# A change to a kernel

A Trainium2 kernel in raw Bass. Each change is traced through the code before it is run; then its result is given, and at the end why.

## The inputs

The reference program's inputs, by name, type and shape:

~~~text
L0_attn_x: float32 [16, 512, 128]
L0_attn_basis: float32 [128, 128]
L0_attn_q_coeffs: float32 [32, 128]
L0_attn_k_coeffs: float32 [32, 128]
L0_attn_v_coeffs: float32 [32, 128]
L0_attn_o_coeffs: float32 [32, 128]
L0_attn_decay_logit: float32 []
L0_attn_out_scale: float32 []
L0_ffn_router_w: float32 [128, 4]
L0_ffn_router_b: float32 [4]
L0_ffn_load_balancer: float32 [4]
L0_ffn_sw_w1: float32 [128, 512]
L0_ffn_sw_w3: float32 [128, 512]
L0_ffn_sw_w2: float32 [512, 128]
L0_ffn_me_eq_w: float32 [128, 128]
L0_ffn_me_eq_b: float32 [128]
L0_ffn_me_wv: float32 [128, 128]
L0_ffn_me_bv: float32 [128]
L0_ffn_me_wo: float32 [128, 128]
L0_ffn_me_bo: float32 [128]
L0_ffn_me_c1w: float32 [128, 256]
L0_ffn_me_c1b: float32 [256]
L0_ffn_me_c2w: float32 [256, 128]
L0_ffn_me_c2b: float32 [128]
L0_ffn_ce_syn_w: float32 [128, 128]
L0_ffn_ce_syn_b: float32 [128]
L0_ffn_ce_wv: float32 [128, 128]
L0_ffn_ce_bv: float32 [128]
L0_ffn_ce_wo: float32 [128, 128]
L0_ffn_ce_bo: float32 [128]
L0_ffn_ce_n1g: float32 [128]
L0_ffn_ce_n1b: float32 [128]
L0_ffn_ce_f1w: float32 [128, 256]
L0_ffn_ce_f1b: float32 [256]
L0_ffn_ce_f2w: float32 [256, 128]
L0_ffn_ce_f2b: float32 [128]
L0_ffn_ce_n2g: float32 [128]
L0_ffn_ce_n2b: float32 [128]
L0_ffn_ce_gen_w: float32 [128, 128]
L0_ffn_ce_gen_b: float32 [128]
L0_ffn_ml_w1: float32 [128, 512]
L0_ffn_ml_b1: float32 [512]
L0_ffn_ml_w2: float32 [512, 128]
L0_ffn_ml_b2: float32 [128]
~~~

## The kernel

This version passes the check below. Parts that the changes do not touch are left out, as marked.

~~~python
from contextlib import ExitStack
import concourse.bass as bass
from concourse import mybir
F32 = mybir.dt.float32
F32R = mybir.dt.float32r
I32 = mybir.dt.int32
ALU = mybir.AluOpType
ACT = mybir.ActivationFunctionType
AX = mybir.AxisListType
P = 128
GROUPS = 16
T = 512
NT = T // P
PAIRS = GROUPS // 2
C = 32
E = 4
I = 512
EPS = 1e-5
DMA_INC = 16
LOADS = [
    [("ce_x0", P + 1), ("ce_wv", P), ("ce_wo", P)],
    [("basisT", P), ("qkT", 4 * C), ("vcT", C), ("ocT", C), ("router", E)],
# ... lines 23 to 27 left out
COL, LOAD_OF, SPAN = {}, {}, []
# ... lines 29 to 31 left out
    for _name, _width in _load:
# ... lines 33 to 36 left out
WCOLS = _at
VECS = ["me_bv", "me_bo", "me_c1b0", "me_c1b1", "ce_bv", "ce_bo", "n1g", "n1b", "f1b0", "f1b1", "f2b",
        "n2g", "n2b", "ml_b10", "ml_b11", "ml_b12", "ml_b13", "ml_b2"]
ROWS = {"gen_b": (0, P), "router_b": (P, E), "balancer": (P + E, E), "decay_logit": (P + 2 * E, 1),
        "out_scale": (P + 2 * E + 1, 1), "me_c2b": (P + 2 * E + 2, P)}
RCOLS = 2 * (P + E + 1)
SPLIT, _at = {}, 0
for _name, _width in (("w1", I), ("w3", I), ("ml", I), ("f1", 2 * P), ("f2", 2 * P), ("w2", I), ("me", 2 * P), ("qk", 4 * C)):
    SPLIT[_name] = _at
    _at += _width
SCOLS = _at
WEIGHT_SPLITS = [(SPLIT["w1"], "sw_w1", 2 * I), (SPLIT["ml"], "ml_w1", I + 2 * P), (SPLIT["f2"], "f2w", 2 * P + I)]
FIRST_SPLITS = 2
EX_BANK = {3: 0, 0: 1, 2: 1, 1: 0}
LOGW = P + E
TOKW = LOGW + 2 * C
B = 32
BEHIND = NT - 1
SWAPS = P // B
ZEROTH = BEHIND * P - 1
DIAGONALS = ZEROTH + 1 + 2 * P
UNITS = ["tok0", "tok1", "tok2", "tok3", "a0", "b0", "c0", "c1", "c2", "c3", "st", "sc",
         "a1", "b1", "f1_0", "f1_1", "a2", "b2", "a3", "b3", "e3", "f2", "m0", "m1"]
NU = len(UNITS)
BANKS = 4
assert 2 * NU % BANKS == 0
class Group:
    def __init__(self, pair, off):
        self.pair, self.off = pair, off
        self.par = off % 2
    def next(self):
        return Group(self.pair, self.off + 1)
    def prev(self):
        return Group(self.pair, self.off - 1)
    def count(self, per, n):
        return self.pair * (2 * per) + (self.off * per + n)
    def half(self, per, n):
        return self.pair * per + (self.off // 2 * per + n)
    def index(self):
        return self.pair * 2 + self.off
    def bank(self, unit):
        return (NU * self.off + UNITS.index(unit)) % BANKS
    def uses_before(self, unit):
        return self.pair * (2 * NU // BANKS) + (NU * self.off + UNITS.index(unit)) // BANKS
def two_more(g):
    return not (isinstance(g.pair, int) and g.pair == PAIRS - 1)
def wait(eng, sem, value):
    if not isinstance(value, int) or value > 0:
        eng.wait_ge(sem, value)
def build(nc: bass.Bass, x: bass.AP, weights: bass.AP, vecs: bass.AP, rows: bass.AP, out: bass.AP):
    with ExitStack() as ctx:
        def sb(name, shape, dt=F32):
            return ctx.enter_context(nc.sbuf_tensor(name, shape, dt))
        def sem(name):
            return ctx.enter_context(nc.semaphore(name))
        W = sb("W", [P, WCOLS])
        VEC = sb("VEC", [P, len(VECS)])
        ROW = sb("ROW", [P, RCOLS])
        WH = sb("WH", [P, SCOLS], F32R)
        WL = sb("WL", [P, SCOLS], F32R)
        TH = sb("TH", [P, TOKW], F32R)
        TL = sb("TL", [P, TOKW], F32R)
        tokb = sb("tokb", [P, P + E])
        ident = sb("ident", [P, P])
# ... lines 101 to 103 left out
        gen_bias = sb("gen_bias", [P, P])
        earlier = sb("earlier", [P, E, E])
        minus1 = sb("minus1", [P, NT])
        eps4 = sb("eps4", [P, NT])
        nhalf = sb("nhalf", [P, NT])
        mask = sb("mask", [P, P])
        reach = sb("reach", [BEHIND * C, BEHIND * P])
        depth = sb("depth", [P, 2])
        scaled = sb("scaled", [P, I])
        table_pick = sb("table_pick", [P, 1])
        decay = sb("decay", [P, 1])
        falling = sb("falling", [1, DIAGONALS])
        X = [sb(f"X{k}", [P, NT, P]) for k in range(2)]
        OUT = [sb(f"OUT{k}", [P, NT, P]) for k in range(2)]
        xn = sb("xn", [P, NT, P])
        xb = sb("xb", [P, NT, P])
        xh = [sb(f"xh{k}", [P, T], F32R) for k in range(2)]
        xl = [sb(f"xl{k}", [P, T], F32R) for k in range(2)]
        kv = sb("kv", [P, NT, 2 * C])
        kd = sb("kd", [P, BEHIND, C])
        qd = sb("qd", [BEHIND * C, BEHIND * P])
        state = sb("state", [BEHIND * C, C])
        foundh, foundl = (sb(name, [NT * C, P], F32R) for name in ("foundh", "foundl"))
        pl = sb("pl", [P, NT, P + E])
        n1 = sb("n1", [P, NT, P])
        Q = sb("Q", [3 * C, T], F32R)
        K = sb("K", [3 * C, T], F32R)
# ... lines 131 to 161 left out
        pr = sb("pr", [P, NT, P])
        e2 = sb("e2", [P, NT, P])
        gate = sb("gate", [P, 4, T])
        S = [ctx.enter_context(nc.psum_tensor(f"S{b}", [P, T], F32)) for b in range(BANKS)]
        TR = ctx.enter_context(nc.psum_tensor("TR", [P, T], F32))
        EX = [ctx.enter_context(nc.psum_tensor(f"EX{b}", [P, NT, P], F32)) for b in range(2)]
        ATT = ctx.enter_context(nc.psum_tensor("ATT", [P, NT, P], F32))
        LAST1 = [EX[EX_BANK[0]][:, 0, :], EX[EX_BANK[3]][:, 0, :], ATT[:, 0, :], S[0][:, 0:P]]
        qk_bank = ATT[:, :, :].rearrange("p t n -> p (t n)")
        turning = [nc.dram_tensor(f"turning{n}", (P, NT, P), F32, kind="Internal").ap() for n in range(2)]
# ... lines 172 to 176 left out
        fold_high = sem("fold_high")
# ... lines 178 to 180 left out
        mask_loaded = sem("mask_loaded")
# ... lines 182 to 198 left out
        x_kept = sem("x_kept")
        e3_kept = sem("e3_kept")
        x_high = sem("x_high")
        x_split = sem("x_split")
        qk_ready = sem("qk_ready")
        qk_high = sem("qk_high")
        qk_split = sem("qk_split")
        kv_taken = sem("kv_taken")
        kd_ready = sem("kd_ready")
        qd_ready = sem("qd_ready")
        found_ready = sem("found_ready")
        found_taken = sem("found_taken")
        found_low = sem("found_low")
# ... lines 212 to 237 left out
        u_read = sem("u_read")
# ... lines 239 to 243 left out
        def w(name, first=0, width=None):
            at, full = COL[name]
            return W[:, at + first:at + first + (full if width is None else width)]
        def vec(name):
            n = VECS.index(name)
            return VEC[:, n:n + 1]
        def row(name):
            at, width = ROWS[name]
            return ROW[:, at:at + width]
        ALL = [S[0], S[1], S[2], S[3], EX[0], EX[1], ATT]
        flat = [b[:, :] if len(b.shape) == 2 else b[:, :, :].rearrange("p t n -> p (t n)") for b in ALL]
        FIRST = ["ce1", "oT", "qkv", "ce", "ce_b"]
        MM = FIRST + ["me1", "gen", "me2", "gen_b", "me", "me_b"]
        TAKEN = [name for name in MM if name not in ("ce1", "oT")]
        SETUP_EX = {"me1": 1, "gen": 0, "me2": 1, "gen_b": 0, "me": 1, "me_b": 1}
        bank_of = [n % len(ALL) if n < len(FIRST) else ALL.index(EX[SETUP_EX[MM[n]]]) for n in range(len(MM))]
        def prod(name, rows_=P, cols=P):
            if name == "me_b":
                return flat[bank_of[MM.index("me")]][:, 2 * P:2 * P + 2]
            return flat[bank_of[MM.index(name)]][0:rows_, 0:cols]
        block = ctx.enter_context(nc.Block())
        def turns(eng, turn, tail):
            turn(Group(0, 0), True, False)
            turn(Group(0, 1), False, False)
            with eng.Fori(1, PAIRS - 1) as i:
                turn(Group(i, 0), False, False)
                turn(Group(i, 1), False, False)
            turn(Group(PAIRS - 1, 0), False, False)
            turn(Group(PAIRS - 1, 1), False, True)
            tail(Group(PAIRS - 1, 1))
        @block.sync
        def _(sp):
            def load_x(g):
                sp.dma_start(X[g.par][:, :, :], x[g.index()].rearrange("(t p) h -> p t h", p=P)) \
                    .then_inc(x_loaded[g.par], DMA_INC)
            load_x(Group(0, 0))
            for n, (a, b) in enumerate(SPAN):
                sp.dma_start(W[:, a:b], weights[:, a:b]).then_inc(w_loaded[n], DMA_INC)
            load_x(Group(0, 1))
            for name in ("gen_b", "me_c2b"):
                at, width = ROWS[name]
                sp.dma_start(row(name), rows[0:1, at:at + width].broadcast_to([P, width])) \
                    .then_inc(bias_rows_loaded, DMA_INC)
            sp.wait_ge(decay_step, DECAY_STEPS)
            diagonals = falling[:, :]
            source, start = diagonals.tensor, diagonals.offset + ZEROTH
            sp.dma_start(depth[:, :], bass.AP(source, start, [diagonals.ap[0], [-1, P], [1, 2]])) \
                .then_inc(depth_loaded, DMA_INC)
            sp.dma_start(mask[:, :], bass.AP(source, start + 1, [diagonals.ap[0], [-1, P], [1, P]])) \
                .then_inc(mask_loaded, DMA_INC)
            for n in range(BEHIND):
                sp.dma_start(reach[n * C:(n + 1) * C, :], bass.AP(source, start - (P - 1) - n * P,
                                                                  [diagonals.ap[0], [0, C], [1, BEHIND * P]])) \
                    .then_inc(mask_loaded, DMA_INC)
            def swap(g, dst, src, way, kept, done):
                sp.dma_start(way, src[:, :, :]).then_inc(kept, DMA_INC)
                sp.wait_ge(kept, g.count(DMA_INC, DMA_INC))
                for j in range(SWAPS):
                    sp.dma_start(dst[j * B:(j + 1) * B, :, :].rearrange("p t (i q) -> p t i q", q=B),
                                 bass.AP(way.tensor, way.offset + j * B, [[T, B], [P, NT], [B * T, P // B], [1, B]])) \
                        .then_inc(done, DMA_INC)
            def swap_x(g):
                sp.wait_ge(x_normed, g.count(NT, NT))
                swap(g.prev(), xb, xn, turning[0], x_kept, x_swapped)
            def swap_e3(g):
                b = g.bank("e3")
                sp.wait_ge(released[b], g.uses_before("e3") + 1)
                swap(g, e3b, e3T, turning[1], e3_kept, e3_swapped)
            def store(g):
                sp.wait_ge(out_ready, g.count(1, 1))
                sp.dma_start(out[g.index()].rearrange("(t p) h -> p t h", p=P), OUT[g.par][:, :, :]) \
                    .then_inc(out_stored[g.par], DMA_INC)
            def turn(g, first, last):
                if not first:
                    swap_e3(g.prev())
                if not last:
                    swap_x(g.next())
                if two_more(g):
                    sp.wait_ge(att_added, g.count(1, 1))
                    load_x(Group(g.pair, g.off + 2))
                if not first:
                    store(g.prev())
            def last_store(g):
                half = NT // 2
                for n in range(2):
                    sp.wait_ge(last_mixed, (n + 1) * half)
                    sp.dma_start(out[g.index()].rearrange("(t p) h -> p t h", p=P)[:, n * half:(n + 1) * half, :],
                                 OUT[g.par][:, n * half:(n + 1) * half, :]).then_inc(out_stored[g.par], DMA_INC)
            turns(sp, turn, last_store)
            for k in range(2):
                sp.wait_ge(out_stored[k], DMA_INC * (PAIRS + k))
        @block.gpsimd
        def _(pool):
            steps = [0]
            def const(ins):
                steps[0] += 1
                ins.then_inc(pool_const, 1)
                pool.wait_ge(pool_const, steps[0])
# ... lines 342 to 352 left out
            def root(k):
                pool.tensor_tensor(veps[k][:, :], mv[k][:, :, 1], eps4[:, :], ALU.add)
                pool.tensor_tensor(negmean[k][:, :], mv[k][:, :, 0], minus1[:, :], ALU.mult)
                pool.drain()
                return pool.tensor_tensor(rstd[k][:, :], veps[k][:, :], nhalf[:, :], ALU.pow)
            def norm(k, src, dst, done):
                root(k)
                pool.drain()
                for t in range(NT):
                    pool.tensor_scalar(dst[:, t, :], src[:, t, 0:P], negmean[k][:, t:t + 1], rstd[k][:, t:t + 1],
                                       ALU.add, ALU.mult).then_inc(done, 1)
            def norm_x(g):
                pool.wait_ge(x_stats, g.count(1, 1))
                norm("x", X[g.par], xn, x_normed)
            pool.wait_ge(x_stats, 1)
            root("x").then_inc(first_root, 1)
            def low_weights(splits):
                for n in splits:
                    first_col, name, width = WEIGHT_SPLITS[n]
                    pool.wait_ge(split_high, n + 1)
                    src = w(name, 0, width)
                    cols = slice(first_col, first_col + width)
                    pool.tensor_tensor(WL[:, cols], src, WH[:, cols], ALU.subtract).then_inc(split_low, 1)
# ... lines 376 to 395 left out
            def root_u(g):
                pool.wait_ge(u_stats, g.count(1, 1))
                pool.tensor_tensor(veps["u"][:, :], mv["u"][:, :, 1], eps4[:, :], ALU.add)
                pool.drain()
                pool.tensor_tensor(rstd["u"][:, :], veps["u"][:, :], nhalf[:, :], ALU.pow).then_inc(u_rstd, 1)
            turns(pool, turn, root_u)
        @block.scalar
        def _(act):
            small = slice(P, P + 2 * E + 2)
            act.dma_start(ROW[:, small], rows[0:1, small].broadcast_to([P, 2 * E + 2])).then_inc(row_loaded, DMA_INC)
            act.dma_start(VEC[:, :], vecs).then_inc(vec_loaded, DMA_INC)
            act.wait_ge(row_loaded, DMA_INC)
            act.activation(table_pick[:, :], row("decay_logit"), ACT.Gelu)
            act.activation(decay[:, :], row("decay_logit"), ACT.Tanh, scale=0.5).then_inc(decay_tanh, 1)
            def take_x(g):
                act.wait_ge(x_turned, g.count(1, 1))
                act.copy(xh[g.par][:, :], TR[:, :]).then_inc(x_high, 1)
            def high_weights(n):
                first_col, name, width = WEIGHT_SPLITS[n]
                act.wait_ge(w_loaded[LOAD_OF[name]], DMA_INC)
                src = w(name, 0, width)
                act.copy(WH[:, first_col:first_col + width], src).then_inc(split_high, 1)
            act.wait_ge(vec_loaded, DMA_INC)
            act.wait_ge(w_loaded[LOAD_OF["ce_x0"]], DMA_INC)
            act.activation(bcast[:, 2, :], w("ce_x0", P, 1).broadcast_to([P, P]), ACT.Identity, bias=vec("ce_bo")) \
                .then_inc(ce_linked, 1)
            act.wait_ge(setup_mm, MM.index("ce1") + 1)
            act.copy(ce_x1[:, :], prod("ce1")).then_inc(ce_linked, 1)
            act.activation(bcast[:, 0, :], prod("ce1", cols=P + 1)[:, P:P + 1].broadcast_to([P, P]), ACT.Identity,
                           bias=vec("ce_bv")).then_inc(ce_linked, 1)
            act.wait_ge(setup_mm, MM.index("oT") + 1)
            act.mul(oT[:, :], prod("oT", C), row("out_scale")[0:C]).then_inc(setup_act, 1)
            act.copy(TH[:, P:LOGW], w("router")).then_inc(setup_act, 1)
            act.wait_ge(setup_mm, MM.index("ce") + 1)
            qkv = prod("qkv", cols=5 * C)
            at = SPLIT["qk"]
            act.copy(WH[:, at:at + 2 * C], qkv[:, 0:2 * C])
            act.copy(WH[:, at + 2 * C:at + 4 * C], qkv[:, C:3 * C])
            act.copy(TH[:, LOGW:TOKW], qkv[:, 3 * C:5 * C]).then_inc(fold_high, 1)
            act.copy(TH[:, 0:P], prod("ce")).then_inc(fold_high, 1)
            high_weights(0)
            act.wait_ge(pool_const, POOL_CONSTS)
            act.wait_ge(setup_act, 1)
            for t in range(NT):
                act.copy(back[t * C:(t + 1) * C, t * P:(t + 1) * P], oT[:, :]).then_inc(back_laid, 1)
            take_x(Group(0, 0))
            act.wait_ge(back_laid, NT)
            act.copy(backh[:, :], back[:, :]).then_inc(back_high, 1)
            high_weights(1)
            act.wait_ge(w_loaded[LOAD_OF["gen_w"]], DMA_INC)
            act.mul(gen_s[:, :], w("gen_w"), vec("n2g")).then_inc(setup_act, 1)
            act.copy(bcast[:, 1, :], vec("n2b").broadcast_to([P, P])).then_inc(setup_act, 1)
            def turn(g, first, last):
                def unit(name):
                    act.wait_ge(unit_ready, g.count(NU, UNITS.index(name) + 1))
                    return S[g.bank(name)], released[g.bank(name)]
                def half_gate(j):
                    a, _ = unit(f"a{j}")
                    act.activation(th[:, j, :], a[:, :], ACT.Tanh, scale=0.5).then_inc(th_ready, 1)
                for t in range(NT):
                    tok, _ = unit(f"tok{t}")
                    act.copy(kv[:, t, :], tok[:, LOGW:TOKW]).then_inc(kv_taken, 1)
                if first:
                    for n in range(FIRST_SPLITS, len(WEIGHT_SPLITS)):
                        high_weights(n)
                act.wait_ge(qk_ready, g.count(1, 1))
                act.copy(Q[:, :], qk_bank[0:3 * C, :]).then_inc(qk_high, 1)
                half_gate(0)
                act.copy(K[0:C, :], qk_bank[3 * C:4 * C, :])
                act.copy(K[C:2 * C, :], qk_bank[3 * C:4 * C, :]).then_inc(qk_high, 1)
                if first:
                    act.wait_ge(depth_loaded, DMA_INC)
                act.wait_ge(kv_taken, g.count(NT, NT))
                act.mul(kd[:, :, :], kv[:, 1:NT, 0:C], depth[:, 0:1]).then_inc(kd_ready, 1)
                for j in range(4):
                    c, free = unit(f"c{j}")
                    act.activation(hid[3][:, j, :], c[:, :], ACT.Gelu, bias=vec(f"ml_b1{j}")).then_inc(free, 1)
                st, free = unit("st")
                act.copy(state[:, :], st[0:BEHIND * C, 0:C]).then_inc(free, 1)
                act.wait_ge(c_turned, g.count(1, 1))
                act.activation(h2[:, :], TR[:, :], ACT.Identity, bias=vec("n1b"), scale=vec("n1g")) \
                    .then_inc(h2_ready, 1)
                act.wait_ge(h2_ready, g.count(1, 1))
                act.copy(h2h[:, :], h2[:, :]).then_inc(h2_high, 1)
                half_gate(1)
                for j in range(4):
                    act.wait_ge(released[g.bank(f"c{j}")], g.uses_before(f"c{j}") + 1)
                    act.copy(hid3h[:, j, :], hid[3][:, j, :]).then_inc(hid3_high, 1)
                act.wait_ge(found_ready, g.count(1, 1))
                act.copy(foundh[:, :], ATT[:, 0, :]).then_inc(found_taken, 1)
                if first:
                    act.wait_ge(w_loaded[LOAD_OF["sw_w2"]], DMA_INC)
                    act.mul(scaled[:, :], w("sw_w2"), 0.5).then_inc(half_done, 1)
                for j in range(2):
                    f, free = unit(f"f1_{j}")
                    act.activation(hid[2][:, j, :], f[:, :], ACT.Relu, bias=vec(f"f1b{j}")).then_inc(free, 1)
                act.wait_ge(released[g.bank("f1_1")], g.uses_before("f1_1") + 1)
                act.copy(hidh[:, :, :], hid[2][:, :, :]).then_inc(hid_high, 1)
                half_gate(2)
                act.wait_ge(lean_ready, g.count(1, 1))
# ... lines 496 to 507 left out
        def _(dve):
            chain = [0]
            def link(ins):
                chain[0] += 1
                ins.then_inc(setup_dve, 1)
                dve.wait_ge(setup_dve, chain[0])
            def x_moments(g):
                dve.wait_ge(x_loaded[g.par], g.half(DMA_INC, DMA_INC))
                for t in range(NT):
                    dve.bn_stats(stats["x"][:, t, :], X[g.par][:, t, :])
                dve.drain()
                for t in range(NT):
                    ins = dve.bn_aggr(mv["x"][:, t, :], stats["x"][:, t, :])
                ins.then_inc(x_stats, 1)
            step = [0]
            def decay_link(ins):
                step[0] += 1
                ins.then_inc(decay_step, 1)
                dve.wait_ge(decay_step, step[0])
# ... lines 527 to 541 left out
            def product(name):
                assert TAKEN[taken[0]] == name
                dve.wait_ge(setup_mm, MM.index(name) + 1)
                taken[0] += 1
            def took(ins):
                ins.then_inc(setup_took, 1)
                dve.wait_ge(setup_took, taken[0])
            dve.tensor_tensor(tokb[:, P:P + E], row("router_b"), row("balancer"), ALU.add)
            product("qkv")
            qkv, at = prod("qkv", cols=5 * C), SPLIT["qk"]
            dve.wait_ge(fold_high, 1)
            dve.tensor_tensor(WL[:, at:at + 2 * C], qkv[:, 0:2 * C], WH[:, at:at + 2 * C], ALU.subtract)
            dve.tensor_tensor(WL[:, at + 2 * C:at + 4 * C], qkv[:, C:3 * C], WH[:, at + 2 * C:at + 4 * C], ALU.subtract)
            took(dve.tensor_tensor(TL[:, LOGW:TOKW], qkv[:, 3 * C:5 * C], TH[:, LOGW:TOKW], ALU.subtract))
            product("ce")
            dve.wait_ge(fold_high, 2)
            took(dve.tensor_tensor(TL[:, 0:P], prod("ce"), TH[:, 0:P], ALU.subtract))
            dve.wait_ge(first_root, 1)
            for t in range(NT):
                dve.tensor_scalar(xn[:, t, :], X[0][:, t, :], negmean["x"][:, t:t + 1], rstd["x"][:, t:t + 1],
                                  ALU.add, ALU.mult).then_inc(x_normed, 1)
            dve.wait_ge(setup_act, 2)
            dve.tensor_tensor(TL[:, P:LOGW], w("router"), TH[:, P:LOGW], ALU.subtract)
            product("ce_b")
            took(dve.tensor_copy(tokb[:, 0:P], prod("ce_b")))
            def x_low(g):
                dve.wait_ge(x_high, g.count(1, 1))
                dve.tensor_tensor(xl[g.par][:, :], TR[:, :], xh[g.par][:, :], ALU.subtract).then_inc(x_split, 1)
            x_low(Group(0, 0))
            dve.wait_ge(back_high, 1)
            dve.tensor_tensor(backl[:, :], back[:, :], backh[:, :], ALU.subtract).then_inc(back_low, 1)
            dve.wait_ge(vec_loaded, DMA_INC)
            def found_rest(g):
                dve.wait_ge(found_taken, g.count(1, 1))
                dve.tensor_tensor(foundl[:, :], ATT[:, 0, :], foundh[:, :], ALU.subtract).then_inc(found_low, 1)
            def fold_first():
                dve.wait_ge(w_loaded[LOAD_OF["me_x0"]], DMA_INC)
                product("me1")
                dve.tensor_scalar(me_x1[:, P:P + 1], prod("me1", cols=P + 1)[:, P:P + 1], vec("me_bv"), None, ALU.add)
                took(dve.tensor_copy(me_x1[:, 0:P], prod("me1")))
                product("gen")
                took(dve.tensor_copy(gen_c[:, :], prod("gen")))
            def fold_second():
                product("me2")
                dve.tensor_scalar(me_x2[:, P:P + 1], prod("me2", cols=P + 1)[:, P:P + 1], vec("me_bo"), None, ALU.add)
                took(dve.tensor_copy(me_x2[:, 0:P], prod("me2")))
                product("gen_b")
                dve.wait_ge(bias_rows_loaded, 2 * DMA_INC)
                took(dve.tensor_tensor(gen_bias[:, :], prod("gen_b"), row("gen_b"), ALU.add))
            def fold_last():
                me = slice(SPLIT["me"], SPLIT["me"] + 2 * P)
                product("me")
                dve.wait_ge(setup_mm, len(MM))
                link(dve.tensor_copy(WH[:, me], prod("me", cols=2 * P)))
                took(dve.tensor_tensor(WL[:, me], prod("me", cols=2 * P), WH[:, me], ALU.subtract))
                product("me_b")
                took(dve.tensor_tensor(me_b[:, :], prod("me_b", cols=2),
                                       VEC[:, VECS.index("me_c1b0"):VECS.index("me_c1b0") + 2], ALU.add))
            def mix(g, e, added, count=None, src=None):
                dve.wait_ge(ex_ready[e], g.count(1, 1))
                dve.wait_ge(added, g.count(1, 1) if count is None else count)
                for t in range(NT):
                    ins = dve.scalar_tensor_tensor(out=OUT[g.par][:, t, :], in0=(src or EX[EX_BANK[e]])[:, t, :],
                                                   scalar=coef[g.par][:, t, e:e + 1], in1=OUT[g.par][:, t, :],
                                                   op0=ALU.mult, op1=ALU.add)
                ins.then_inc(ex_taken[e], 1)
            def expert2_scale(g):
                dve.wait_ge(u_rstd, g.count(1, 1))
                dve.wait_ge(ex_ready[2], g.count(1, 1))
                for t in range(NT):
                    ins = dve.scalar_tensor_tensor(out=e2[:, t, :], in0=EX[EX_BANK[2]][:, t, :],
                                                   scalar=rstd["u"][:, t:t + 1], in1=gen_bias[:, :],
                                                   op0=ALU.mult, op1=ALU.add)
                ins.then_inc(ex_taken[2], 1)
            def expert2_add(g):
                dve.wait_ge(ex_taken[2], g.count(1, 1))
                dve.wait_ge(ex_taken[3], g.count(1, 1))
                for t in range(NT):
                    ins = dve.scalar_tensor_tensor(out=OUT[g.par][:, t, :], in0=e2[:, t, :],
                                                   scalar=coef[g.par][:, t, 2:3], in1=OUT[g.par][:, t, :],
                                                   op0=ALU.mult, op1=ALU.add)
                ins.then_inc(out_ready, 1)
            def expert0(g):
                mix(g, 0, bias1_added)
            def expert1(g):
                mix(g, 1, ex_taken[0])
            def u_moments(g):
                dve.wait_ge(u_turned, g.count(1, 1))
                for t in range(NT):
                    ins = dve.bn_stats(stats["u"][:, t, :], ATT[:, t, :])
                ins.then_inc(u_read, 1)
            def u_combine(g):
                dve.drain()
                for t in range(NT):
                    ins = dve.bn_aggr(mv["u"][:, t, :], stats["u"][:, t, :])
                ins.then_inc(u_stats, 1)
            def turn_next(g):
                dve.wait_ge(route_step, g.count(ROUTE_STEPS, ROUTE_STEPS - 1))
                dve.wait_ge(h2_ready, g.count(1, 1))
                dve.wait_ge(x_swapped, g.count(SWAPS * DMA_INC, SWAPS * DMA_INC))
                dve.transpose(TR[:, :], xb[:, :, :].rearrange("p t n -> p (t n)")).then_inc(x_turned, 1)
            def turn(g, first, last):
                def unit(name):
                    dve.wait_ge(unit_ready, g.count(NU, UNITS.index(name) + 1))
                    return S[g.bank(name)], released[g.bank(name)]
                def masked_scores():
                    sc, free = unit("sc")
                    dve.tensor_tensor(pr[:, :, :], sc[:, :].rearrange("p (s t) -> p s t", s=NT),
                                      mask[:, :].unsqueeze(1).broadcast_to([P, NT, P]), ALU.mult).then_inc(free, 1)
                def silu(j):
                    dve.wait_ge(th_ready, g.count(4, j + 1))
                    a, a_free = S[g.bank(f"a{j}")], released[g.bank(f"a{j}")]
                    dve.scalar_tensor_tensor(out=gate[:, j, :], in0=th[:, j, :], scalar=1.0, in1=a[:, :],
                                             op0=ALU.add, op1=ALU.mult).then_inc(a_free, 1)
                    b, b_free = unit(f"b{j}")
                    dve.wait_ge(a_free, g.uses_before(f"a{j}") + 1)
                    dve.tensor_tensor(hid[0][:, j, :], gate[:, j, :], b[:, :], ALU.mult).then_inc(b_free, 1)
                rs = [0]
                def route(ins):
                    rs[0] += 1
                    ins.then_inc(route_step, 1)
                    dve.wait_ge(route_step, g.count(ROUTE_STEPS, rs[0]))
# ... lines 664 to 672 left out
                for t in range(NT):
                    dve.wait_ge(kv_taken, g.count(NT, t + 1))
                    dve.tensor_tensor(pl[:, t, :], S[g.bank(f"tok{t}")][:, 0:LOGW], tokb[:, :], ALU.add) \
                        .then_inc(released[g.bank(f"tok{t}")], 1)
                for t in range(NT):
                    b = g.bank(f"tok{t}")
                    dve.wait_ge(released[b], g.uses_before(f"tok{t}") + 1)
                    dve.bn_stats(stats["c"][:, t, :], pl[:, t, 0:P])
                dve.drain()
                for t in range(NT):
                    ins = dve.bn_aggr(mv["c"][:, t, :], stats["c"][:, t, :])
                ins.then_inc(c_stats, 1)
                dve.wait_ge(qk_high, g.count(2, 1))
                dve.tensor_tensor(Q[C:2 * C, :], qk_bank[C:2 * C, :], Q[C:2 * C, :], ALU.subtract)
                silu(0)
                if not first:
                    u_combine(g.prev())
                dve.wait_ge(qk_high, g.count(2, 2))
                dve.tensor_tensor(K[2 * C:3 * C, :], qk_bank[3 * C:4 * C, :], K[C:2 * C, :], ALU.subtract) \
                    .then_inc(qk_split, 1)
                if first:
                    x_moments(g.next())
                if first:
                    fold_first()
                if not first:
                    expert0(g.prev())
                if first:
                    dve.wait_ge(mask_loaded, (1 + BEHIND) * DMA_INC)
                dve.tensor_tensor(qd[:, :], qk_bank[0:BEHIND * C, 0:BEHIND * P], reach[:, :], ALU.mult) \
                    .then_inc(qd_ready, 1)
                masked_scores()
                dve.wait_ge(h2_high, g.count(1, 1))
                dve.tensor_tensor(h2l[:, :], h2[:, :], h2h[:, :], ALU.subtract).then_inc(h2_low, 1)
                if first:
                    fold_second()
# ... lines 708 to 724 left out
                dve.scalar_tensor_tensor(out=lean[:, :, :], in0=topsum.unsqueeze(2).broadcast_to([P, NT, E]),
                                         scalar=-0.5, in1=logit, op0=ALU.mult, op1=ALU.add).then_inc(lean_ready, 1)
                route(dve.tensor_scalar(half[:, :, :], rank, 1.5, 0.5, ALU.is_lt, ALU.mult))
                if not first:
# ... lines 729 to 739 left out
                if not first:
                    wait(dve, ex_taken[3], g.prev().count(1, 0))
                    dve.wait_ge(e3_swapped, g.prev().count(SWAPS * DMA_INC, SWAPS * DMA_INC))
                    dve.transpose(e3t[:, :, :].rearrange("p t n -> p (t n)"), e3b[:, :, :].rearrange("p t n -> p (t n)")) \
                        .then_inc(ex_ready[3], 1)
# ... lines 745 to 778 left out
                def zero(t):
                    dve.wait_ge(last_zero, t + 1)
                    dve.scalar_tensor_tensor(out=OUT[g.par][:, t, :], in0=S[t][:, 0:P],
                                             scalar=coef[g.par][:, t, 0:1], in1=OUT[g.par][:, t, :],
                                             op0=ALU.mult, op1=ALU.add).then_inc(last_step, 1)
# ... lines 784 to 806 left out
        def _(pe):
            done = [0]
            def setup(name, n_out, lhsT, rhs=None, rows_=P):
                assert MM[done[0]] == name
                before = [n for n in range(done[0]) if bank_of[n] == bank_of[done[0]]]
                if before:
                    after(MM[before[-1]])
                pairs = ((lhsT, rhs),) if rhs is not None else lhsT
                for n, (a, b) in enumerate(pairs):
                    ins = pe.matmul(prod(name, rows_, n_out), a, b, start=(n == 0), stop=(n == len(pairs) - 1))
                ins.then_inc(setup_mm, 1)
                done[0] += 1
            def after(name):
                pe.wait_ge(setup_took, TAKEN.index(name) + 1)
# ... lines 821 to 830 left out
            def idle_products(count, cols):
                for _ in range(count):
                    pe.matmul(ATT[:, 0, :][:, 0:cols], ident[:, :], W[:, 0:cols], start=True, stop=True)
            def turn_x(g):
                for t in range(NT):
                    pe.wait_ge(x_normed, g.count(NT, t + 1))
                    ins = pe.transpose(TR[:, t * P:(t + 1) * P], xn[:, t, :], ident[:, :])
                ins.then_inc(x_turned, 1)
# ... lines 839 to 841 left out
            def fold_first():
                pe.wait_ge(w_loaded[LOAD_OF["me_x0"]], DMA_INC)
                setup("me1", P + 1, w("me_wv"), w("me_x0"))
                pe.wait_ge(setup_act, ACT_SETUP)
                setup("gen", P, center[:, :], gen_s[:, :])
            def fold_second():
                after("me1")
                setup("me2", P + 1, w("me_wo"), me_x1[:, :])
                setup("gen_b", P, bcast[:, 1, :], w("gen_w"))
            def fold_last():
                after("me2")
                setup("me", 2 * P, me_x2[:, 0:P], w("me_c1w"))
                for j in range(2):
                    ins = pe.matmul(prod("me_b")[:, j:j + 1], w("me_c1w", j * P, P),
                                    me_x2[:, P:P + 1], start=True, stop=True)
                ins.then_inc(setup_mm, 1)
            after("ce_b")
            def expert0(g):
                wait(pe, ex_taken[2], g.count(1, 0))
                b = g.bank("b3")
                pe.wait_ge(released[b], g.uses_before("b3") + 1)
                for t in range(NT):
                    for j in range(4):
                        ins = pe.matmul(EX[EX_BANK[0]][:, t, :], hid[0][:, j, t * P:(t + 1) * P],
                                        scaled[:, j * P:(j + 1) * P], start=(j == 0), stop=(j == 3))
                ins.then_inc(ex_ready[0], 1)
            def expert3(g):
                pe.wait_ge(ex_taken[1], g.prev().count(1, 1))
                b = g.bank("e3")
                pe.wait_ge(released[b], g.uses_before("e3") + 1)
                for t in range(NT):
                    ins = pe.transpose(EX[EX_BANK[3]][:, t, :], e3T[:, t, :], ident[:, :])
                ins.then_inc(ex_ready[3], 1)
            def expert1(g):
                wait(pe, ex_taken[1], g.count(1, 0))
                b = g.bank("m1")
                pe.wait_ge(released[b], g.uses_before("m1") + 1)
                for t in range(NT):
                    for j in range(2):
                        ins = pe.matmul(EX[EX_BANK[1]][:, t, :], hid[1][:, j, t * P:(t + 1) * P],
                                        w("me_c2w", j * P, P), start=(j == 0), stop=(j == 1))
                ins.then_inc(ex_ready[1], 1)
            def expert2(g):
                pe.wait_ge(ex_taken[0], g.count(1, 1))
                for t in range(NT):
                    ins = pe.matmul(EX[EX_BANK[2]][:, t, :], u[:, t * P:(t + 1) * P], gen_c[:, :],
                                    start=True, stop=True)
                ins.then_inc(ex_ready[2], 1)
            def last_experts(g):
# ... lines 891 to 906 left out
                for t in range(NT):
                    if t == 0:
                        pe.wait_ge(ex_taken[2], g.prev().count(1, 1))
                    elif t == 1:
                        pe.wait_ge(ex_taken[3], g.count(1, 1))
                    elif t == 2:
                        pe.wait_ge(u_read, g.count(1, 1))
                    else:
                        pe.wait_ge(last_step, 2)
# ... lines 916 to 919 left out
            def turn(g, first, last):
                def fill(name):
                    wait(pe, released[g.bank(name)], g.uses_before(name))
                    return S[g.bank(name)]
                def three(name, col, hi, lo):
                    bank = fill(name)
                    wh, wl = WH[:, col:col + P], WL[:, col:col + P]
                    pe.matmul(bank[:, :], wh, hi, start=True, stop=False)
                    pe.matmul(bank[:, :], wh, lo, start=False, stop=False)
                    pe.matmul(bank[:, :], wl, hi, start=False, stop=True).then_inc(unit_ready, 1)
                h, l = xh[g.par][:, :], xl[g.par][:, :]
                def gates(j):
                    three(f"a{j}", SPLIT["w1"] + j * P, h, l)
                    three(f"b{j}", SPLIT["w3"] + j * P, h, l)
# ... lines 934 to 936 left out
                    pe.matmul(bank[:, 0:TOKW], h[:, t * P:(t + 1) * P], TH[:, :], start=True, stop=False)
                    pe.matmul(bank[:, 0:TOKW], h[:, t * P:(t + 1) * P], TL[:, :], start=False, stop=False)
                    pe.matmul(bank[:, 0:TOKW], l[:, t * P:(t + 1) * P], TH[:, :], start=False, stop=True) \
                        .then_inc(unit_ready, 1)
                if first:
                    fold_first()
                if not first:
                    pe.wait_ge(u_read, g.prev().count(1, 1))
                wh, wl = (m[:, SPLIT["qk"]:SPLIT["qk"] + 4 * C] for m in (WH, WL))
                pe.matmul(qk_bank, wh, h, start=True, stop=False)
                pe.matmul(qk_bank, wh, l, start=False, stop=False)
                pe.matmul(qk_bank, wl, h, start=False, stop=True).then_inc(qk_ready, 1)
                if first:
                    pe.wait_ge(split_low, 1)
                gates(0)
                if first:
                    pe.wait_ge(split_low, 2)
                for j in range(4):
                    three(f"c{j}", SPLIT["ml"] + j * P, h, l)
                pe.wait_ge(kd_ready, g.count(1, 1))
                bank = fill("st")
                for n in range(BEHIND):
                    ins = pe.matmul(bank[n * C:(n + 1) * C, 0:C], kd[:, n, :], kv[:, n + 1, C:2 * C],
                                    start=True, stop=True)
                ins.then_inc(unit_ready, 1)
                for t in range(NT):
                    pe.wait_ge(c_normed, g.count(NT, t + 1))
                    ins = pe.transpose(TR[:, t * P:(t + 1) * P], n1[:, t, :], ident[:, :])
                ins.then_inc(c_turned, 1)
                pe.wait_ge(qk_split, g.count(1, 1))
                bank = fill("sc")
                for s in range(NT):
                    here = slice(s * P, (s + 1) * P)
                    ins = pe.matmul(bank[:, here], K[:, here], Q[:, here], start=True, stop=True)
                ins.then_inc(unit_ready, 1)
                gates(1)
                if not first:
                    expert1(g.prev())
                if not first:
                    expert2(g.prev())
                for name in ("sc", "st"):
                    b = g.bank(name)
                    pe.wait_ge(released[b], g.uses_before(name) + 1)
                pe.wait_ge(qd_ready, g.count(1, 1))
                for t in range(NT):
                    ins = pe.matmul(ATT[t * C:(t + 1) * C, 0, :], kv[:, t, C:2 * C], pr[:, t, :],
                                    start=True, stop=(t == NT - 1))
                for t in range(BEHIND):
                    ins = pe.matmul(ATT[t * C:(t + 1) * C, 0, :], state[:, :], qd[:, t * P:(t + 1) * P],
                                    start=False, stop=True)
                ins.then_inc(found_ready, 1)
                if first:
# ... lines 989 to 998 left out
                pe.matmul(qk_bank, foundl[:, :], backh[:, :], start=False, stop=False)
                pe.matmul(qk_bank, foundh[:, :], backl[:, :], start=False, stop=True).then_inc(att_ready, 1)
                gates(2)
                gates(3)
# ... lines 1003 to 1032 left out
                b = g.bank("f2")
                pe.wait_ge(released[b], g.uses_before("f2") + 1)
                pe.wait_ge(att_added, g.count(1, 1))
                for t in range(NT):
# ... lines 1037 to 1041 left out
ROUTE_STEPS = 10
DECAY_STEPS = 10
DECAY_BEFORE_X = 8
IDLE_BEFORE = 5
IDLE_BEHIND = 3
POOL_CONSTS = 11
ACT_SETUP = 4
def kernel(**inputs):
# ... lines 1050 to 1053 left out
    def chunks(m):
        return np.concatenate([m[j * P:(j + 1) * P] for j in range(m.shape[0] // P)], axis=1)
# ... lines 1056 to 1086 left out
    args = [nc.dram_tensor(n, v.shape, mybir.dt.from_np(v.dtype), kind="ExternalInput").ap()
            for n, v in arrays.items()]
    out = nc.dram_tensor("out", (GROUPS, T, P), F32, kind="ExternalOutput").ap()
# ... lines 1090 to 1093 left out
~~~

## The check

Each version is built for the chip and then run in the instruction-level simulator with its race detector on. The run must end, and the outputs must be finite and agree with the reference within bounds. A version can fail by a data race, a semaphore race, a deadlock, NaN or inf, wrong values, a read of memory that it has not written, or a refusal by the build. The simulator fills memory that was never written with NaN and refuses most reads of bytes that still belong to an earlier tile.

## Change 1, to the kernel above

~~~diff
--- before.py
+++ after.py
@@ -41,7 +41,7 @@
         "out_scale": (P + 2 * E + 1, 1), "me_c2b": (P + 2 * E + 2, P)}
 RCOLS = 2 * (P + E + 1)
 SPLIT, _at = {}, 0
-for _name, _width in (("w1", I), ("w3", I), ("ml", I), ("f1", 2 * P), ("f2", 2 * P), ("w2", I), ("me", 2 * P), ("qk", 4 * C)):
+for _name, _width in (("w1", I), ("w3", I), ("ml", I), ("f1", 2 * P), ("f2", 2 * P), ("w2", I), ("me", 2 * P)):
     SPLIT[_name] = _at
     _at += _width
 SCOLS = _at
@@ -49,7 +49,7 @@
 FIRST_SPLITS = 2
 EX_BANK = {3: 0, 0: 1, 2: 1, 1: 0}
 LOGW = P + E
-TOKW = LOGW + 2 * C
+TOKW = LOGW + 3 * C
 B = 32
 BEHIND = NT - 1
 SWAPS = P // B
@@ -107,7 +107,8 @@
         eps4 = sb("eps4", [P, NT])
         nhalf = sb("nhalf", [P, NT])
         mask = sb("mask", [P, P])
-        reach = sb("reach", [BEHIND * C, BEHIND * P])
+        reach = sb("reach", [2 * C, BEHIND * P])
+        reach_far = sb("reach_far", [C, BEHIND * P])
         depth = sb("depth", [P, 2])
         scaled = sb("scaled", [P, I])
         table_pick = sb("table_pick", [P, 1])
@@ -119,7 +120,7 @@
         xb = sb("xb", [P, NT, P])
         xh = [sb(f"xh{k}", [P, T], F32R) for k in range(2)]
         xl = [sb(f"xl{k}", [P, T], F32R) for k in range(2)]
-        kv = sb("kv", [P, NT, 2 * C])
+        kv = sb("kv", [P, NT, 3, 2, C])
         kd = sb("kd", [P, BEHIND, C])
         qd = sb("qd", [BEHIND * C, BEHIND * P])
         state = sb("state", [BEHIND * C, C])
@@ -202,6 +203,7 @@
         x_split = sem("x_split")
         qk_ready = sem("qk_ready")
         qk_high = sem("qk_high")
+        q_again = sem("q_again")
         qk_split = sem("qk_split")
         kv_taken = sem("kv_taken")
         kd_ready = sem("kd_ready")
@@ -292,8 +294,9 @@
             sp.dma_start(mask[:, :], bass.AP(source, start + 1, [diagonals.ap[0], [-1, P], [1, P]])) \
                 .then_inc(mask_loaded, DMA_INC)
             for n in range(BEHIND):
-                sp.dma_start(reach[n * C:(n + 1) * C, :], bass.AP(source, start - (P - 1) - n * P,
-                                                                  [diagonals.ap[0], [0, C], [1, BEHIND * P]])) \
+                to = reach[n * C:(n + 1) * C, :] if n < 2 else reach_far[:, :]
+                sp.dma_start(to, bass.AP(source, start - (P - 1) - n * P,
+                                          [diagonals.ap[0], [0, C], [1, BEHIND * P]])) \
                     .then_inc(mask_loaded, DMA_INC)
             def swap(g, dst, src, way, kept, done):
                 sp.dma_start(way, src[:, :, :]).then_inc(kept, DMA_INC)
@@ -428,10 +431,8 @@
             act.copy(TH[:, P:LOGW], w("router")).then_inc(setup_act, 1)
             act.wait_ge(setup_mm, MM.index("ce") + 1)
             qkv = prod("qkv", cols=5 * C)
-            at = SPLIT["qk"]
-            act.copy(WH[:, at:at + 2 * C], qkv[:, 0:2 * C])
-            act.copy(WH[:, at + 2 * C:at + 4 * C], qkv[:, C:3 * C])
-            act.copy(TH[:, LOGW:TOKW], qkv[:, 3 * C:5 * C]).then_inc(fold_high, 1)
+            act.copy(TH[:, LOGW:LOGW + 2 * C], qkv[:, C:3 * C])
+            act.copy(TH[:, LOGW + 2 * C:TOKW], qkv[:, 4 * C:5 * C]).then_inc(fold_high, 1)
             act.copy(TH[:, 0:P], prod("ce")).then_inc(fold_high, 1)
             high_weights(0)
             act.wait_ge(pool_const, POOL_CONSTS)
@@ -454,19 +455,20 @@
                     act.activation(th[:, j, :], a[:, :], ACT.Tanh, scale=0.5).then_inc(th_ready, 1)
                 for t in range(NT):
                     tok, _ = unit(f"tok{t}")
-                    act.copy(kv[:, t, :], tok[:, LOGW:TOKW]).then_inc(kv_taken, 1)
+                    both = tok[:, LOGW:TOKW].rearrange("p (a c) -> p a c", a=3).unsqueeze(2).broadcast_to([P, 3, 2, C])
+                    act.copy(kv[:, t, :, :, :], both).then_inc(kv_taken, 1)
                 if first:
                     for n in range(FIRST_SPLITS, len(WEIGHT_SPLITS)):
                         high_weights(n)
+                half_gate(0)
                 act.wait_ge(qk_ready, g.count(1, 1))
-                act.copy(Q[:, :], qk_bank[0:3 * C, :]).then_inc(qk_high, 1)
-                half_gate(0)
-                act.copy(K[0:C, :], qk_bank[3 * C:4 * C, :])
-                act.copy(K[C:2 * C, :], qk_bank[3 * C:4 * C, :]).then_inc(qk_high, 1)
+                act.copy(Q[0:2 * C, :], qk_bank[0:2 * C, :]).then_inc(qk_high, 1)
+                act.copy(K[0:2 * C, :], qk_bank[2 * C:4 * C, :]).then_inc(qk_high, 1)
+                act.copy(Q[2 * C:3 * C, :], qk_bank[0:C, :]).then_inc(q_again, 1)
                 if first:
                     act.wait_ge(depth_loaded, DMA_INC)
                 act.wait_ge(kv_taken, g.count(NT, NT))
-                act.mul(kd[:, :, :], kv[:, 1:NT, 0:C], depth[:, 0:1]).then_inc(kd_ready, 1)
+                act.mul(kd[:, :, :], kv[:, 1:NT, 1, 0, :], depth[:, 0:1]).then_inc(kd_ready, 1)
                 for j in range(4):
                     c, free = unit(f"c{j}")
                     act.activation(hid[3][:, j, :], c[:, :], ACT.Gelu, bias=vec(f"ml_b1{j}")).then_inc(free, 1)
@@ -548,11 +550,11 @@
                 dve.wait_ge(setup_took, taken[0])
             dve.tensor_tensor(tokb[:, P:P + E], row("router_b"), row("balancer"), ALU.add)
             product("qkv")
-            qkv, at = prod("qkv", cols=5 * C), SPLIT["qk"]
+            qkv = prod("qkv", cols=5 * C)
             dve.wait_ge(fold_high, 1)
-            dve.tensor_tensor(WL[:, at:at + 2 * C], qkv[:, 0:2 * C], WH[:, at:at + 2 * C], ALU.subtract)
-            dve.tensor_tensor(WL[:, at + 2 * C:at + 4 * C], qkv[:, C:3 * C], WH[:, at + 2 * C:at + 4 * C], ALU.subtract)
-            took(dve.tensor_tensor(TL[:, LOGW:TOKW], qkv[:, 3 * C:5 * C], TH[:, LOGW:TOKW], ALU.subtract))
+            dve.tensor_tensor(TL[:, LOGW:LOGW + 2 * C], qkv[:, C:3 * C], TH[:, LOGW:LOGW + 2 * C], ALU.subtract)
+            took(dve.tensor_tensor(TL[:, LOGW + 2 * C:TOKW], qkv[:, 4 * C:5 * C], TH[:, LOGW + 2 * C:TOKW],
+                                   ALU.subtract))
             product("ce")
             dve.wait_ge(fold_high, 2)
             took(dve.tensor_tensor(TL[:, 0:P], prod("ce"), TH[:, 0:P], ALU.subtract))
@@ -682,9 +684,9 @@
                 for t in range(NT):
                     ins = dve.bn_aggr(mv["c"][:, t, :], stats["c"][:, t, :])
                 ins.then_inc(c_stats, 1)
+                silu(0)
                 dve.wait_ge(qk_high, g.count(2, 1))
                 dve.tensor_tensor(Q[C:2 * C, :], qk_bank[C:2 * C, :], Q[C:2 * C, :], ALU.subtract)
-                silu(0)
                 if not first:
                     u_combine(g.prev())
                 dve.wait_ge(qk_high, g.count(2, 2))
@@ -698,7 +700,9 @@
                     expert0(g.prev())
                 if first:
                     dve.wait_ge(mask_loaded, (1 + BEHIND) * DMA_INC)
-                dve.tensor_tensor(qd[:, :], qk_bank[0:BEHIND * C, 0:BEHIND * P], reach[:, :], ALU.mult) \
+                dve.wait_ge(q_again, g.count(1, 1))
+                dve.tensor_tensor(qd[0:2 * C, :], qk_bank[0:2 * C, 0:BEHIND * P], reach[:, :], ALU.mult)
+                dve.tensor_tensor(qd[2 * C:3 * C, :], qk_bank[0:C, 0:BEHIND * P], reach_far[:, :], ALU.mult) \
                     .then_inc(qd_ready, 1)
                 masked_scores()
                 dve.wait_ge(h2_high, g.count(1, 1))
@@ -940,15 +944,16 @@
                         .then_inc(unit_ready, 1)
                 if first:
                     fold_first()
-                if not first:
-                    pe.wait_ge(u_read, g.prev().count(1, 1))
-                wh, wl = (m[:, SPLIT["qk"]:SPLIT["qk"] + 4 * C] for m in (WH, WL))
-                pe.matmul(qk_bank, wh, h, start=True, stop=False)
-                pe.matmul(qk_bank, wh, l, start=False, stop=False)
-                pe.matmul(qk_bank, wl, h, start=False, stop=True).then_inc(qk_ready, 1)
                 if first:
                     pe.wait_ge(split_low, 1)
                 gates(0)
+                if not first:
+                    pe.wait_ge(u_read, g.prev().count(1, 1))
+                for t in range(NT):
+                    pe.wait_ge(kv_taken, g.count(NT, t + 1))
+                    ins = pe.transpose(qk_bank[:, t * P:(t + 1) * P],
+                                       kv[:, t, 0:2, :, :].rearrange("p a b c -> p (a b c)"), ident[:, :])
+                ins.then_inc(qk_ready, 1)
                 if first:
                     pe.wait_ge(split_low, 2)
                 for j in range(4):
@@ -956,7 +961,7 @@
                 pe.wait_ge(kd_ready, g.count(1, 1))
                 bank = fill("st")
                 for n in range(BEHIND):
-                    ins = pe.matmul(bank[n * C:(n + 1) * C, 0:C], kd[:, n, :], kv[:, n + 1, C:2 * C],
+                    ins = pe.matmul(bank[n * C:(n + 1) * C, 0:C], kd[:, n, :], kv[:, n + 1, 2, 0, :],
                                     start=True, stop=True)
                 ins.then_inc(unit_ready, 1)
                 for t in range(NT):
@@ -964,6 +969,7 @@
                     ins = pe.transpose(TR[:, t * P:(t + 1) * P], n1[:, t, :], ident[:, :])
                 ins.then_inc(c_turned, 1)
                 pe.wait_ge(qk_split, g.count(1, 1))
+                pe.wait_ge(q_again, g.count(1, 1))
                 bank = fill("sc")
                 for s in range(NT):
                     here = slice(s * P, (s + 1) * P)
@@ -979,7 +985,7 @@
                     pe.wait_ge(released[b], g.uses_before(name) + 1)
                 pe.wait_ge(qd_ready, g.count(1, 1))
                 for t in range(NT):
-                    ins = pe.matmul(ATT[t * C:(t + 1) * C, 0, :], kv[:, t, C:2 * C], pr[:, t, :],
+                    ins = pe.matmul(ATT[t * C:(t + 1) * C, 0, :], kv[:, t, 2, 0, :], pr[:, t, :],
                                     start=True, stop=(t == NT - 1))
                 for t in range(BEHIND):
                     ins = pe.matmul(ATT[t * C:(t + 1) * C, 0, :], state[:, :], qd[:, t * P:(t + 1) * P],
~~~

### Trace

1. Inventory, in diff order.
 - `SPLIT` loses `"qk"`, so WH/WL are 128 columns narrower. `TOKW` goes from 196 to 228.
 - `reach` becomes [64, 384]; new `reach_far` is [32, 384].
 - `kv` becomes [P, 4, 3, 2, 32]. New semaphore `q_again`.
 - SP: the third reach DMA goes to `reach_far`.
 - ACT setup: the WH copies go; TH gets `qkv[C:3C]` and `qkv[4C:5C]`.
 - ACT turn: `kv` is a doubled copy, `half_gate(0)` moves before `qk_ready`, and Q, K and Q again are copied in three pieces. `kd` reads `kv[:, 1:NT, 1, 0, :]`.
 - DVE setup: TL in two pieces. DVE turn: `silu(0)` moves before the `qk_high` wait; `qd` is written in two pieces after `q_again`.
 - PE: three qk matmuls become four transposes of `kv` into ATT, after `gates(0)`. It also waits on `q_again` before sc; `st` and the attention read `kv[..., 2, 0, :]`.

2. Removed name. Printed users of `SPLIT["qk"]` were ACT's copies, DVE's subtractions and PE's `wh, wl`; all three are gone. The other offsets precede `"qk"`, so they are unchanged.

3. Which columns of `qkv` hold what? The old WH held blocks 0,1,1,2 of `qkv`. Old Q rows were blocks 0,1,1 and K came from row block 3, which is block 2. The three-term product `K.T Q` uses K = (kh, kh, kl) and Q = (block 0 high, block 1 low, block 1 high). It is a split product only if blocks 0 and 1 are both q. The old `kv` took block 3 as k (for `kd`) and block 4 as v. Local scores used block 2 and the carried state used block 3, under mask and reach from the same `falling` row, so both must be the same k. The host packing is left out, but `("qkT", 4 * C), ("vcT", C)` fits q, q, k, k, v.

4. New TH from LOGW: blocks 1, 2, then 4, that is q, k, v. `a=3` splits 96 columns into three of 32, and `unsqueeze(2).broadcast_to([P, 3, 2, C])` doubles each: q q k k v v. `kv[:, t, 0:2, :, :]` flattened is 128 contiguous elements q q k k, so transposed rows are 0:32 q, 32:64 q, 64:96 k, 96:128 k. Index 1 is k for `kd` ([P,3,32] on both sides) and index 2 is v for `st` and the attention. The values agree with the old meaning.

5. TH/TL coverage. TH: 0:128 from `ce`, 128:132 router, 132:196 and 196:228 from the two copies. TL: the same four ranges in DVE. `fold_high` is incremented by the second TH copy; does it cover the first? Both run on ACT, whose queue the Trainium skill's PSUM page calls strict FIFO, and engine-attached updates fire at completion. DVE reads the first range by subtraction into TL under that wait. `took` still fires once for qkv, so `TAKEN` indices hold. The token output is 228 columns of a 512-column bank, and `tok[:, LOGW:TOKW]` is all written.

6. Legality of the copies. The kv copy has three free dims with a step-0 dim on the PSUM source, and its output is SBUF fp32. `K[0:2C]` from `qk_bank[2C:4C]` starts at partition 64 and lands at 0 with 64 partitions. `Q[2C:3C]` from `qk_bank[0:C]` moves 0 to 64. All starts are quadrant multiples and partitions come from dim 0. PE transposes are fp32 in, fp32 PSUM out, 128 columns each, all in the single bank ATT. Each may clear the bank's written bits, but nothing accumulates among them, and the following att group opens with `start=True`.

7. Q and K contents. ACT: Q[0:64] = qh, qh (`qk_high` 2g+1); K[0:64] = kh, kh (2g+2); Q[64:96] = qh (`q_again` g+1). DVE: Q[32:64] = q − qh after the first increment; K[64:96] = bank[96:128] − K[32:64] after the second. Result Q = (qh, ql, qh), K = (kh, kh, kl): unchanged. PE waits `qk_split`, whose instruction follows the Q subtraction on DVE, and `q_again`, before sc. Every row of both operands is written.

8. PSUM collision in ATT? DVE's Q subtraction reads quadrant 1 while ACT may read quadrants 2 and 3, or 0. DVE's K subtraction reads quadrant 3 after the K copy completes, while ACT may read quadrant 0. The skill's PSUM page says different quadrants of one bank may be accessed together. The risky pair is DVE's qd reading quadrant 0 against ACT's last copy; `dve.wait_ge(q_again, g.count(1, 1))` closes it. PE's overwrite of ATT by att waits `qd_ready` and already waited `q_again`.

9. qd. The first piece multiplies rows 0:64 by `reach`, the second rows 0:32 (q) by `reach_far`, out at 64:96. `reach_far` starts at partition 0, and each instruction has one SBUF input. The DMA loop still makes three increments, so `(1 + BEHIND) * DMA_INC` = 64 is right. `qd_ready` sits on the second write of one engine.

10. kv lifetimes. PE reads kv[t] after `kv_taken` ≥ 4g+t+1; only ACT increments it, in t order. ACT rewrites kv[t] in g+1 after that group's tok unit, which PE issues after every transpose, st and att of group g, and the skill says MATMULs complete in order. Q, K and qd rewrites in g+1 hang on `qk_ready` of g+1, also later on PE than group g's readers.

11. Does moving qk after `gates(0)` lose an ordering? ATT's old content is guarded by `u_read` of g.prev(), kept before the transposes. Gates write S banks only: a0 in bank 0, b0 in bank 1, each waiting for one release from tok0/tok1 when g.off=0, pair 0. For th[:,0] in g+1, a0's fill follows the bank's release by the earlier silu. `silu(0)` now rewrites hid[0][:,0] earlier; is PE's expert0 of the previous group done? `silu(0)` waits b0's unit. Its call site is left out, but DVE consumes `ex_ready[0]` of g.prev() before `masked_scores`, on whose release PE's att depends. No expert0 call stands in the printed turn up to there, so it precedes b0 unless it hides in 934 to 936, ahead of b0 anyway.

12. Deadlock, first turn. ACT takes four tok units, `high_weights(2)`, then a0. PE: tok needs nothing from qk; `fold_first` needs `setup_act` 4, all incremented before ACT's turn, and `ce_b` taken; `split_low` 1 follows `split_high` 1 from setup. Gates(0) then need only DVE's pl adds. ACT does th0; DVE does silu(0), releasing a0 and b0. PE transposes need `kv_taken` 1..4, already given. ACT then does Q, K, Q again, and DVE follows. c2 (bank 0) and c3 (bank 1) need silu(0)'s releases, now earlier than before. No cycle.

13. Middle and last turns. In group g>0 PE waits `u_read` of g−1 after the gates. `u_moments` must lie on DVE before `u_combine(g.prev())`, and no printed line between the tok adds and silu(0) holds it, so it precedes silu(0). The last turn uses the same counts: `q_again` reaches 16 and every wait asks g+1. It has one incrementer.

14. Space: WH/WL −1024 bytes, TH/TL +256, kv +2048, `reach_far` +1536: a net of +2816 bytes per partition. The total cannot be formed.

15. No fault was found. The riskiest new access is ACT's late read of ATT rows 0:32 with its write of Q[64:96], closed by the two `q_again` waits (PE before sc, DVE before qd). What remains is hidden users of the old `kv` or `qk` layout, and the builder's taste for the broadcast copy. The forecast is a pass.

Verdict before the run: it passes the check (chance of passing: 84 in 100).

### Result

The version passed the check. It also gave the right result on a Trainium2 chip.

## Why change 1 passed

A near version failed with a data race:

~~~text
PsumBankConflict: PSUM bank conflict (core 0): DVE READ(ATT) and the earlier Activation READ(ATT) both use PSUM bank 7, partitions 0-31, and nothing orders them: the earlier instruction is Activation instruction #31 and engine DVE is only synchronized with Activation instructions through #30.
Prior Instruction I-536 : ACT TensorCopy out=[dt.float32r@Q_set+32768:[[512, 32], [1, 512]]] in=[dt.float32@ATT_set:[[512, 32], [1, 512]]]  update:S[q_again]++1
Current Instruction I-1119 : DVE TensorTensor wait:S[mask_loaded]>=64 out=[dt.float32@qd_set:[[384, 64], [1, 384]]] in=[dt.float32@ATT_set:[[512, 64], [1, 384]], dt.float32@reach_set:[[384, 64], [1, 384]]] op=AluOpType.mult 
~~~

From that version to this one:

~~~diff
--- before.py
+++ after.py
@@ -701,6 +701,6 @@
                 if first:
                     dve.wait_ge(mask_loaded, (1 + BEHIND) * DMA_INC)
+                dve.wait_ge(q_again, g.count(1, 1))
                 dve.tensor_tensor(qd[0:2 * C, :], qk_bank[0:2 * C, 0:BEHIND * P], reach[:, :], ALU.mult)
-                dve.wait_ge(q_again, g.count(1, 1))
                 dve.tensor_tensor(qd[2 * C:3 * C, :], qk_bank[0:C, 0:BEHIND * P], reach_far[:, :], ALU.mult) \
                     .then_inc(qd_ready, 1)
~~~

The place most easily broken is ATT's partitions 0-31. The change makes ACT read them a second time, after K, with `act.copy(Q[2 * C:3 * C, :], qk_bank[0:C, :]).then_inc(q_again, 1)`. DVE's first `qd` multiply reads `qk_bank[0:2 * C, ...]`, which includes the same partitions. `qk_high` is raised before that last ACT copy, so it does not cover it. Here `dve.wait_ge(q_again, g.count(1, 1))` stands before both `qd` multiplies.

The near version had the same wait between the two multiplies, so only the second was ordered. Its message names the pair: I-536, writing `Q_set+32768` and updating `q_again`, and I-1119, the [64, 384] multiply into `qd_set`. Both read ATT in bank 7, partitions 0-31, and DVE is synchronized only through Activation #30, while the copy is #31.

The deciding rule is in the message and in the Trainium skill's PSUM page: two engines must not access one bank and 32-partition quadrant unordered, reads against reads included. The page measured such a pair raising `PSUM_COLLISION` and mostly returning wrong data.

The other overlapping work is kept apart by quadrant: the Q subtraction reads 32-63, the K subtraction 96-127, each behind its `qk_high` wait.

The trace in hindsight. The forecast was right. Step 8 decided it: it named DVE's `qd` read of quadrant 0 against ACT's last copy and the `q_again` wait that orders them, which is exactly the near version's fault. The byte sum of step 14, -1024 + 256 + 2048 + 1536 = 2816, recounts correctly. Step 3 inferred the host packing q, q, k, k, v, whose lines are left out, and steps 11 and 13 rested on unprinted call sites for `expert0` and `u_moments`. The simulator pass settles, for the simulator, the doubts of step 15 about the builder's acceptance of the broadcast copy and hidden users of the old layout. The right result on the chip is reported separately and supports the packing too.

To carry over. When a change adds a later read of a PSUM quadrant on one engine, check that every other engine's access to that bank and quadrant, reads included, that is not already ordered before that last read waits for it, and that the wait precedes the first piece of a split instruction.
